# A change to a kernel

A Trainium2 kernel in raw Bass. Each change is traced through the code before it is run; then its result is given, and at the end why.

## The inputs

The reference program's inputs, by name, type and shape:

~~~text
x: float32 [6250, 256]
src: int32 [100000]
dst: int32 [100000]
L0_gnn_W1: float32 [256, 256]
L0_gnn_b1: float32 [256]
L0_gnn_W2: float32 [256, 256]
L0_gnn_b2: float32 [256]
L0_ffn_W_gat: float32 [256, 16]
L0_ffn_att_src: float32 [4, 4]
L0_ffn_att_dst: float32 [4, 4]
L0_ffn_b_gat: float32 [16]
L0_ffn_ln_gamma: float32 [16]
L0_ffn_ln_beta: float32 [16]
L0_ffn_W1: float32 [4, 256, 512]
L0_ffn_b1: float32 [4, 512]
L0_ffn_W2: float32 [4, 512, 256]
L0_ffn_b2: float32 [4, 256]
L0_ffn_edge_index: int32 [2, 131072]
~~~

## The kernel

This version passes the check below. Parts that the changes do not touch are left out, as marked.

~~~python
import concourse.bass as bass
from concourse import mybir
from contextlib import ExitStack
import itertools
F32, BF16, F16, I32 = mybir.dt.float32, mybir.dt.bfloat16, mybir.dt.float16, mybir.dt.int32
ALU = mybir.AluOpType
ACT = mybir.ActivationFunctionType
AX = mybir.AxisListType.X
RMAX = bass.bass_isa.ReduceOp.max
P = 128
N = 6250
D = 256
DC = D // P
NT = (N + P - 1) // P
# ... lines 15 to 21 left out
SETS = 4
# ... lines 23 to 25 left out
WIN = P
# ... lines 27 to 58 left out
def plan_layer1():
    build, apply, hist = {}, {}, {}
    step, chunk, done, closed = 0, 0, 0, {}
    free, current, queue = [0, 0], None, []
    for k in range(G1):
# ... lines 64 to 76 left out
        if current is None and queue and closed[queue[0]] < k:
            current, done = queue.pop(0), 0
# ... lines 79 to 94 left out
BUILD_IN, APPLY_IN, HIST_IN = plan_layer1()
# ... lines 96 to 101 left out
AGGC = N + WIN + (-(N + WIN)) % P
EF = 131072
FT = EF // P
HEADS, NE = 4, 4
# ... lines 106 to 108 left out
PIECES = 3
VAL = HE + HEADS
BT = 4
FG = FT // BT
ST = 2
TT = ST * BT
FSTEPS = FT // TT
STEPS = 76
FI = STEPS // SETS
FM = STEPS * ST
H0, H1 = 576, 800
# ... lines 120 to 127 stand in the diff
WORD = 0x40000000
EPS = 1e-5
# ... lines 130 to 132 left out
def program(nc, x, src, src_rest, dst, dst_rest, w1, b1, w2, b2, w_gat, att_src, att_dst, b_gat,
# ... lines 134 to 138 left out
    dest_tab = nc.dram_tensor("dest_tab", (AGGC, PIECES * 2 * HEADS), BF16).ap()
    yx_dram = nc.dram_tensor("yx_dram", (NT, P, (NE + 1) * D), F32).ap()
    held = []
    with ExitStack() as top:
# ... lines 143 to 173 left out
        node.update(e_self=sb("e_self", [P, NT, HEADS]), cnt=sb("same_cnt", [P, NT]),
                    top=node_part(4 * HEADS).rearrange("p (a b h) -> p a b h", a=2, b=2),
# ... lines 176 to 220 left out
        self.eng, self.sem, self.n = eng, sem, 0
# ... lines 222 to 243 left out
    def sem(name):
        held.append(nc.alloc_semaphore(name))
        return held[-1]
    return sem
class Sorter:
# ... lines 249 to 259 left out
    def vector_steps(self, dve):
# ... lines 261 to 267 left out
        def exchange(j):
            nonlocal count, cur
            lo, hi = halves(key[cur], j)
            to_lo, to_hi = halves(key[1 - cur], j)
            v.tensor_tensor(to_lo, lo, hi, ALU.min)
            v.tensor_tensor(to_hi, lo, hi, ALU.max).then_inc(self.stage_done, 1)
# ... lines 274 to 285 left out
        def change():
            nonlocal changes, cur, count
            dve.sem_inc(self.ready, 1)
# ... lines 289 to 297 left out
        for level in range(1, self.COL + 1):
# ... lines 299 to 303 left out
            elif level == self.COL - 1:
                lo, hi = halves(key[cur], level)
# ... lines 306 to 334 left out
    def before(self, n):
# ... lines 336 to 342 left out
def prologue(g, src, src_rest, dst, dst_rest):
    nc, x_sb, iota, ident = g["nc"], g["x_sb"], g["iota"], g["ident"]
    src_i, dst_left, nrel, row_i = g["src_i"], g["dst_left"], g["nrel"], g["row_i"]
    with ExitStack() as c:
        def sb(name, shape, dt=F32):
            return c.enter_context(nc.sbuf_tensor(name, shape, dt))
        sem = semaphores(nc, g["held"])
# ... lines 350 to 369 left out
        scale = sb("scale", [P, NT])
# ... lines 371 to 376 left out
        S = {n: sem("s_" + n) for n in names}
# ... lines 378 to 396 left out
        def _(pool):
# ... lines 398 to 416 left out
            first = dst_left[0:1, :]
# ... lines 418 to 535 left out
        def _(act):
            A = nc.scalar
# ... lines 538 to 563 left out
            for t in range(NT):
                if t % 3 == 2:
                    continue
                A.activation(x_sb[:, t, :], x_sb[:, t, :], ACT.Identity, bias=shift[:, t:t + 1],
                             scale=scale[:, t:t + 1]).then_inc(S["ta"], 1)
# ... lines 569 to 589 left out
        self.idx, self.gath, self.oh, self.summed, self.add, self.ch = (
            sem(f"left_{n}") for n in ("idx", "gath", "oh", "sum", "add", "ch"))
# ... lines 592 to 645 left out
def aggregate1(g):
    nc, agg, iota, row_i = g["nc"], g["agg"], g["iota"], g["row_i"]
    x_sb, a_buf, a_tab = g["x_sb"], g["a_buf"], g["a_tab"]
    with ExitStack() as c:
# ... lines 650 to 652 left out
        def sem(name):
            return sem_of(f"{name}_1")
# ... lines 655 to 671 left out
        cleared, applied, stored = sem("cleared"), sem("applied"), sem("stored")
# ... lines 673 to 694 left out
        def _(act):
            A = nc.scalar
# ... lines 697 to 797 left out
        def _(pe):
            t_ = nc.tensor
            for k in range(G1):
# ... lines 801 to 818 left out
                if k in APPLY_IN:
                    a, first, end = APPLY_IN[k]
# ... lines 821 to 839 left out
def transform(g):
# ... lines 841 to 845 left out
    with ExitStack() as c:
        sem = semaphores(nc, g["held"])
# ... lines 848 to 850 left out
        stored = sem("t_st")
# ... lines 852 to 871 left out
        def _(act):
            for t in range(NT):
                act.wait_ge(t_lin, t + 1)
                nc.scalar.activation(x_sb[:, t, :], lin[:, t % B, :], ACT.Relu,
                                     scale=g["rs_out"][:, t:t + 1]).then_inc(t_hid, 1)
# ... lines 877 to 889 left out
def aggregate2(g, node):
# ... lines 891 to 897 left out
    with ExitStack() as c:
# ... lines 899 to 901 left out
        def sem(name):
            return sem_of(f"{name}_2")
# ... lines 904 to 956 left out
        def _(act):
            A = nc.scalar
# ... lines 959 to 994 left out
        def _(dve):
# ... lines 996 to 1009 left out
            def unpack(step):
                word = sorter.result[:, :].bitcast(I32).rearrange("q (r p) -> q p r", p=P)
                spare = g["key"][0] if sorter.result is g["key"][1] else g["key"][1]
# ... lines 1013 to 1023 left out
                dve.sem_inc(hused, 2)
# ... lines 1025 to 1027 left out
                dve.sem_inc(s_row, 1)
# ... lines 1029 to 1038 left out
                dve.sem_inc(s_far, 1)
# ... lines 1040 to 1051 left out
            for k in range(G2 + 1):
                if k in apply_add_in:
# ... lines 1054 to 1056 left out
                    before = adds_before(k) - 1 - DC
                    for h in range(DC):
                        dve.wait_ge(added, before + h)
# ... lines 1060 to 1127 left out
def finish_nodes(g, node, node_tab, dest_tab, yx_dram, w_gat, att_src, att_dst, expert, expert_in):
# ... lines 1129 to 1135 left out
    with ExitStack() as c:
        def sb(name, shape, dt=F32):
            return c.enter_context(nc.sbuf_tensor(name, shape, dt))
        sem = semaphores(nc, g["held"])
# ... lines 1140 to 1149 left out
        real = sb("real", [P, 2])
        top = node["top"]
        z = sb("z_g", [P, NT, HEADS])
        spare = sb("spare_g", [P, PIECES * 2 * HEADS], BF16)
# ... lines 1154 to 1159 left out
        S = {n: sem("n_" + n) for n in
             ("w",
              "small",
              "ex",
              "mm",
# ... lines 1165 to 1172 left out
              "tr",
              "xt",
# ... lines 1175 to 1185 stand in the diff
            with nc.allow_non_contiguous_dma(reason="2048 biases, once"):
                sp.dma_start(expert["b1"][:, :], eb1.rearrange("e (c p) -> p (e c)", p=P)).then_inc(S["small"], 16)
            sp.dma_start(expert["b2"][:, :, :], eb2.partition_broadcast(P)).then_inc(S["small"], 16)
            for k in range(NB):
                t = (k + 1) * TB
                sp.wait_ge(S["x1"], t)
                sp.dma_start(yx_dram[k * TB:t, :, NE * D:(NE + 1) * D].rearrange("t p d -> p t d"),
# ... lines 1193 to 1199 stand in the diff
            sp.wait_ge(S["small"], 32)
            sp.wait_ge(S["x1st"], 16 * NB)
            sp.wait_ge(S["ex"], 16 * (NE + 1))
            sp.wait_ge(S["st"], 48)
        @b.gpsimd
        def _(pool):
            nc.gpsimd.memset(real[:, 0:1], 1.0).then_inc(S["real"], 1)
            pool.wait_ge(S["real"], 1)
# ... lines 1208 to 1216 stand in the diff
                                           top[:, 0, :, :].rearrange("p a h -> p (a h)"), P, RMAX).then_inc(S["all"], 1)
        @b.vector
# ... lines 1219 to 1225 stand in the diff
                step(v.tensor_copy(h[:, at, :], ps_h[k % 2][:, 0:TB * HE].rearrange("p (t v) -> p t v", t=TB)))
                dve.sem_inc(S["hc"], 1)
# ... lines 1228 to 1237 left out
            for k in range(NB):
                for t in range(k * TB, (k + 1) * TB + 2):
                    if t < (k + 1) * TB:
                        dve.wait_ge(S["mm"], t + 1)
# ... lines 1242 to 1254 left out
                dve.sem_inc(S["var"], 1)
# ... lines 1256 to 1260 left out
                dve.sem_inc(S["ab"], 1)
            features(NB - 2)
            features(NB - 1)
            dve.wait_ge(S["real"], 2)
# ... lines 1265 to 1271 left out
            dve.sem_inc(S["top"], 1)
            dve.wait_ge(S["all"], 1)
# ... lines 1274 to 1277 left out
            dve.sem_inc(S["tab"], 1)
# ... lines 1279 to 1281 left out
            dve.sem_inc(S["z"], 1)
# ... lines 1283 to 1287 left out
        def _(act):
            A = nc.scalar
            for k in range(NB + 1):
                if k >= 1:
                    for t in range((k - 1) * TB, k * TB):
                        act.wait_ge(S["tr"], t + 1)
                        A.activation(xt[:, :, t * P:(t + 1) * P],
                                     ps_t[t % 2][:, 0:D].rearrange("p (c n) -> p c n", c=DC), ACT.Copy).then_inc(S["xt"], 1)
                if k < NB:
                    at = slice(k * TB, (k + 1) * TB)
                    act.wait_ge(S["var"], k + 1)
                    A.activation(root[:, at], dev[:, at], ACT.Sqrt).then_inc(S["root"], 1)
                    act.wait_ge(S["ab"], k + 1)
                    for t in range(k * TB, (k + 1) * TB):
                        A.activation(xn[:, t % (2 * TB), :], x_sb[:, t, :], ACT.Identity, bias=shift[:, t:t + 1],
                                     scale=dev[:, t:t + 1]).then_inc(S["xn"], 1)
            act.wait_ge(S["z"], 1)
            A.activation(node["e_self"][:, :, :], z[:, :, :], ACT.Exp).then_inc(S["e"], 1)
        @b.tensor
        def _(pe):
            mm = nc.tensor.matmul
# ... lines 1309 to 1318 left out
            for k in range(NB + 1):
                if k < NB:
                    for t in range(k * TB, (k + 1) * TB):
# ... lines 1322 to 1326 left out
                        last.then_inc(S["mm"], 1)
# ... lines 1328 to 1341 left out
def own_guards(nc, held, node, ident, iota, tile_base, ed, node_tab, dest_tab):
    as_, ad, top = node["as_"], node["ad"], node["top"]
    with ExitStack() as c:
        def sb(name, shape, dt=F32):
            return c.enter_context(nc.sbuf_tensor(name, shape, dt))
        sem = semaphores(nc, held)
# ... lines 1348 to 1394 left out
        def _(act):
            def stage(k, L, n):
                act.wait_ge(L["max"], n + 1)
                nc.scalar.activation(idx[:, :], ed["src_i"][:, bass.ds(k * BT, BT)], ACT.Copy).then_inc(L["idx"], 1)
# ... lines 1399 to 1407 left out
        def _(dve):
# ... lines 1409 to 1430 left out
            with cond(dve):
# ... lines 1432 to 1434 left out
                dve.sem_inc(L["max"], 1)
                with dve.Fori(0, FG) as k:
                    terms(k, L)
                    v.tensor_copy(rel[:, :], ed["rel"][:, bass.ds(k * BT, BT)]).then_inc(L["rel"], 1)
                    w = dve.value_load(ed["win_i"][0:1, bass.ds(k, 1)], min_val=0, max_val=N)
                    maximum(k, L, k, w)
                with left(dve):
                    L = loops[1]
                    dve.sem_inc(L["max"], 1)
# ... lines 1444 to 1450 left out
                dve.sem_inc(g_fin, 1)
# ... lines 1452 to 1467 left out
                dve.sem_inc(g_z, 1)
# ... lines 1469 to 1499 left out
def gat_edges(nc, xt, node, ident, iota_bf, tile_base, ed, node_tab, dest_tab, yx_dram,
              b_gat, ln_gamma, ln_beta, expert, out):
    with ExitStack() as c:
# ... lines 1503 to 1506 left out
        def sem(name, ctx=c):
            return ctx.enter_context(nc.semaphore(name))
        sums = sb("sums", [PIECES * VAL, AGGC])
        y_keep = sb("y_keep", [P, KEEP, NE * D])
        hid = [sb(f"ehid{s}", [P, FC, P]) for s in range(2)]
        ps_h = [pb(f"ps_eh{s}") for s in range(2)]
        ps_y = [pb(f"ps_ey{s}") for s in range(2)]
# ... lines 1514 to 1519 stand in the diff
            win = [sb(f"ewin{s}", [P, ST, W], BF16, m) for s in range(SETS)]
# ... lines 1521 to 1528 left out
            y_sb = y_keep[:, KEEP - 1, :].rearrange("p (e d) -> p e d", e=NE)
# ... lines 1530 to 1532 left out
            S = {n: sem("e_" + n, m) for n in
                 ("id",
# ... lines 1535 to 1544 left out
                  "ev",
# ... lines 1546 to 1548 left out
                  "ymm",
                  "y",
                  "yst",
                  "yfree")}
            gath = [sem(f"e_gath{s}", m) for s in range(SETS)]
            winl = [sem(f"e_winl{s}", m) for s in range(SETS)]
            L = {n: sem("l_" + n, m) for n in
                 ("idx", "gath", "win", "oh", "t", "tcopy", "ad", "z", "e", "row", "val", "sum", "ev", "zc", "vc", "half")}
            b = m.enter_context(nc.Block())
# ... lines 1558 to 1571 stand in the diff
                        with sp.Fori(0, NT) as t:
                            sp.wait_ge(L["ev"], k * NT + t + 1)
                            for g in range(ST):
                                sp.dma_start(win[0][:, g, :], dest_tab[bass.ds(t * P, P), :]).then_inc(L["win"], 16)
            def gathers(s, done):
                for t in range(TT):
                    nc.gpsimd.indirect_dma_start(nrow[s][:, t, :], None, node_tab, bass.IndirectOffsetOnAxis(
                        ap=idx[s][:, t:t + 1], axis=0)).then_inc(done, 16)
            @b.gpsimd
            def _(pool):
                def body(i, steps):
                    for s in range(steps):
                        pool.wait_ge(S["idx"], i * SETS + s + 1)
                        pool.nop(nofuse=True)
                        gathers(s, gath[s])
# ... lines 1587 to 1595 left out
            def _(act):
                A = nc.scalar
                def stage(j, s, done):
                    A.activation(idx[s][:, :], ed["src_i"][:, bass.ds(j * TT, TT)], ACT.Copy).then_inc(done, 1)
                def windows(j, s):
                    for g in range(ST):
                        w = act.value_load(ed["win_i"][0:1, bass.ds(j * ST + g, 1)], min_val=0, max_val=N)
                        act.dma_start(win[s][:, g, :], dest_tab[bass.ds(w, WIN), :]).then_inc(winl[s], 16)
                def turned(j, s):
                    act.wait_ge(S["t"], j + 1)
                    act.wait_ge(S["ad"], j + SETS - 1)
                    A.activation(oh_t[s % 2][:, :, :].rearrange("p t e -> p (t e)"), ps_t[:, :],
                                 ACT.Copy).then_inc(S["tcopy"], 1)
                def weights(j, s):
                    act.wait_ge(S["z"], j + 2)
                    A.activation(val[s % 2][:, :, HE:VAL], z[s % 2][:, :, :], ACT.Exp).then_inc(S["e"], 1)
                def gelu(n, e):
                    act.wait_ge(S["h"], n + 1)
                    act.wait_ge(S["ymm"], n + 1)
                    for f in range(FC):
# ... lines 1616 to 1622 stand in the diff
                            act.wait_ge(S["row"], j + 1)
                            act.wait_ge(S["ad"], j + SETS)
# ... lines 1625 to 1631 stand in the diff
                            weights(j + 1, (s + 1) % SETS)
# ... lines 1633 to 1644 stand in the diff
                        act.wait_ge(L["ev"], k * NT + 1)
                        stage(k, 0, L["idx"])
                        with act.Fori(0, NT) as t:
                            act.wait_ge(L["t"], k * NT + t + 1)
                            A.activation(oh_t[0][:, :, :].rearrange("p t e -> p (t e)"), ps_t[:, :],
                                         ACT.Copy).then_inc(L["tcopy"], 1)
                            act.wait_ge(L["z"], k * NT + t + 1)
                            A.activation(val[0][:, :, HE:VAL], z[0][:, :, :], ACT.Exp).then_inc(L["e"], 1)
            @b.vector
            def _(dve):
                v = nc.vector
                dve.sem_inc(S["y"], 2)
# ... lines 1657 to 1663 stand in the diff
                        last = v.tensor_scalar(oh[s][:, t, :], iota_bf[:, :], ed["rel"][:, bass.ds(j * TT + t, 1)], None,
                                               ALU.is_equal)
                    last.then_inc(S["oh"], 1)
                def exponents(s, chain, n, done):
# ... lines 1668 to 1678 left out
                    v.tensor_scalar(zz, zz, CAP, None, ALU.min).then_inc(done, 1)
                def weighted(s, chain, n, row, done):
# ... lines 1681 to 1693 left out
                    v.tensor_tensor(piece[h][:, :, 2, :], rest[:, :, :], piece[h][:, :, 1, :], ALU.subtract).then_inc(done, 1)
                row0 = {S["row"]: 2, L["row"]: 1}
                def evacuate(j, s):
                    dve.wait_ge(S["used"], j + SETS + 1)
                    for g in range(ST):
                        k = j * ST + g
                        dve.wait_ge(S["ev"], k + 2 * ST)
                        w = dve.value_load(ed["win_i"][0:1, bass.ds(k, 1)], min_val=0, max_val=N)
# ... lines 1702 to 1709 stand in the diff
                    else:
                        to = y_keep[:, bass.ds(tile - NOUT, 1), e * D:(e + 1) * D].rearrange("p a d -> p (a d)")
                    v.tensor_tensor(to, ps_y[e % 2][:, 0:D], b2[:, e, :], ALU.add).then_inc(S["y"], 1)
                def step_exponents(i, j, s):
# ... lines 1714 to 1720 stand in the diff
                        dve.wait_ge(S["used"], j + SETS - 1)
                        weighted(s, S["vch"], j, S["row"], S["val"])
                        if not last or s + 3 < SETS:
                            onehots(j + 3, (s + 3) % SETS)
                        if not first or s > 0:
# ... lines 1726 to 1750 stand in the diff
                    dve.sem_inc(L["ev"], 1)
                    with dve.Fori(0, FSTEPS) as k:
                        with dve.Fori(0, NT) as t:
                            n = k * NT + t
                            dve.wait_ge(L["ev"], n + 1)
                            v.tensor_scalar(left_rel[:, :], ed["left"][:, bass.ds(k * TT, TT)],
                                            tile_base[:, bass.ds(t, 1)], None, ALU.subtract).then_inc(L["oh"], 1)
# ... lines 1758 to 1773 left out
                            last.then_inc(L["ev"], 1)
            @b.tensor
            def _(pe):
                mm = nc.tensor.matmul
                pe.sem_inc(S["used"], SETS)
                pe.sem_inc(S["ad"], SETS)
                pe.sem_inc(S["tcopy"], 1)
                pe.sem_inc(S["hh"], 2)
                pe.sem_inc(S["ymm"], 2)
                def turn(s, done):
                    for t in range(TT):
                        last = nc.tensor.transpose(ps_t[:, t * P:(t + 1) * P], oh[s][:, t, :], ident_bf[:, :])
                    last.then_inc(done, 1)
                def destinations(s, half, done):
# ... lines 1788 to 1790 left out
                    last.then_inc(done, 1)
                def add_up(s, half, done):
# ... lines 1793 to 1797 left out
                    last.then_inc(done, 1)
# ... lines 1799 to 1802 left out
                def step_destinations(i, j, s):
                    pe.wait_ge(S["tcopy"], j + 2)
                    pe.wait_ge(winl[s], (i + 1) * (16 * ST))
                    pe.wait_ge(S["z"], j + 1)
                    destinations(s, s % 2, S["ad"])
                def step_sums(j, s):
                    pe.wait_ge(S["val"], j + 1)
                    pe.wait_ge(S["ev"], j * ST + ST)
                    add_up(s, s % 2, S["used"])
                def up(tile, n, e):
                    pe.wait_ge(S["hh"], n + 1)
                    for f in range(FC):
                        for h in range(DC):
                            last = mm(ps_h[e % 2][:, f * P:(f + 1) * P], w1[:, h, e, f * P:(f + 1) * P],
                                      xt[:, h, bass.ds(tile * P, P)], start=(h == 0), stop=(h == DC - 1), skip_group_check=True)
                    last.then_inc(S["h"], 1)
                def down(n, e):
                    pe.wait_ge(S["hh"], n + 3)
                    pe.wait_ge(S["y"], n + 1)
                    for f in range(FC):
# ... lines 1823 to 1850 stand in the diff
                        with pe.Fori(0, NT) as t:
                            n = k * NT + t
# ... lines 1853 to 1855 left out
                            pe.wait_ge(L["win"], (n + 1) * (16 * ST))
# ... lines 1857 to 1859 left out
        route(nc, c, sb, pb, sem, sums, xt, y_keep, hid, ps_h, ps_y, expert, ed["room"], node, ident, node_tab, yx_dram,
              b_gat, ln_gamma, ln_beta, out)
def route(nc, c, sb, pb, sem, sums, xt, y_keep, hid, ps_h, ps_y, expert, room, node, ident, node_tab, yx_dram,
          b_gat, ln_gamma, ln_beta, out):
# ... lines 1864 to 1869 stand in the diff
    w1, w2, b1, b2 = (expert[n] for n in ("w1", "w2", "b1", "b2"))
    S = sb("S", [P, NT, VAL])
# ... lines 1872 to 1878 left out
    gate = sb("r_gate", [P, NT, NE])
# ... lines 1880 to 1883 left out
    assert Q * TG == NOUT and TG * NX <= FA * P and FA <= NOUT + KEEP
    yx = [a.rearrange("p (a d) -> p a d", d=NX) for a in
          (xt_flat[:, 0:TG * NX], xt_flat[:, AGGC:AGGC + TG * NX], room[:, 0:TG * NX])]
    CUT = 9
    x_at = [a.rearrange("p (a d) -> p a d", d=D) for a in
            (xt_flat[:, TG * NX:TG * NX + CUT * D], xt_flat[:, AGGC + TG * NX:AGGC + TG * NX + CUT * D],
             room[:, TG * NX:TG * NX + (KEEP + NDIR - 2 * CUT) * D])]
    assert TG * NX + CUT * D <= FA * P and CUT <= KEEP <= 2 * CUT
# ... lines 1892 to 1897 left out
    r_par, r_ch, r_tr, r_red, r_act, r_actd = (sem(f"r_{n}") for n in ("parl", "ch", "tr", "red", "act", "actd"))
    r_in = [sem(f"r_in{s}") for s in range(F)]
# ... lines 1900 to 1913 stand in the diff
            done[0] += 1
            dve.wait_ge(r_ymm, n + 1)
            if n < UK:
                v.tensor_tensor(y_keep[:, tile - NOUT, e * D:(e + 1) * D], ps_y[n % 2][:, 0:D], b2[:, e, :],
                                ALU.add).then_inc(r_y, 1)
                return
            if n > UK:
                dve.wait_ge(r_dir, n - UK)
            v.tensor_tensor(part[n % 2][:, :], ps_y[n % 2][:, 0:D], b2[:, e, :], ALU.add).then_inc(r_y, 1)
            dve.wait_ge(r_y, n + 1)
            x = x_late(tile - NOUT)
# ... lines 1925 to 1931 stand in the diff
            four = lambda a: a.rearrange("p t (h e) -> p t h e", h=HEADS)
# ... lines 1933 to 2014 left out
            step(v.tensor_tensor(gate[:, :, :], gate[:, :, :], cnt[:, :, :], ALU.mult))
            step(v.tensor_reduce(mean[:, :, 0], gate[:, :, :], AX, ALU.add))
            step(v.reciprocal(mean[:, :, 1], mean[:, :, 0]))
            step(v.tensor_tensor(gate[:, :, :], gate[:, :, :], mean[:, :, 1].unsqueeze(2).to_broadcast([P, NT, NE]), ALU.mult))
# ... lines 2019 to 2046 stand in the diff
    def _(sp):
        for n, a in enumerate((b_gat, ln_gamma, ln_beta)):
            sp.dma_start(par[:, n, :], a.partition_broadcast(P)).then_inc(r_par, 16)
# ... lines 2050 to 2079 stand in the diff
            for e in range(2):
                pool.wait_ge(r_kadd, k * 3 + e + 1)
                nc.gpsimd.tensor_tensor(x_late(k), x_late(k), y[:, e * D:(e + 1) * D], ALU.add).then_inc(r_kadd, 1)
            if k + 1 in (CUT, KEEP):
                first = 0 if k + 1 == CUT else CUT
# ... lines 2085 to 2090 stand in the diff
        A = nc.scalar
        def gelu(n):
            e = n % NE
            act.wait_ge(r_h, n + 1)
            if n >= 2:
                act.wait_ge(r_ymm, n - 1)
            for f in range(FC):
                last = A.activation(hid[n % 2][:, f, :], ps_h[n % 2][:, f * P:(f + 1) * P], ACT.Gelu,
                                    bias=b1[:, e * FC + f:e * FC + f + 1])
            last.then_inc(r_hh, 1)
        def weigh_kept(k):
            if NOUT + k >= FA:
                act.wait_ge(r_y, (NOUT + k - FA + 1) * NE)
# ... lines 2104 to 2109 stand in the diff
                A.activation(same[:, :, :], same[:, :, :], ACT.Exp).then_inc(r_actd, 1)
            elif i == 2:
# ... lines 2112 to 2129 stand in the diff
        def up(n):
            tile, e = FA + n // NE, n % NE
            if n >= 2:
                pe.wait_ge(r_hh, n - 1)
            for f in range(FC):
                for h in range(DC):
                    last = mm(ps_h[n % 2][:, f * P:(f + 1) * P], w1[:, h, e, f * P:(f + 1) * P],
                              xt[:, h, tile * P:(tile + 1) * P], start=(h == 0), stop=(h == DC - 1), skip_group_check=True)
            last.then_inc(r_h, 1)
        def down(n):
            pe.wait_ge(r_hh, n + 1)
            if n >= 2:
                pe.wait_ge(r_y, n - 1)
            for f in range(FC):
                last = mm(ps_y[n % 2][:, 0:D], hid[n % 2][:, f, :], w2[:, n % NE, f, :], start=(f == 0),
                          stop=(f == FC - 1), skip_group_check=True)
            last.then_inc(r_ymm, 1)
# ... lines 2147 to 2170 left out
    cut = EFULL * P
# ... lines 2172 to 2195 left out
~~~

## The check

Each version is built for the chip and then run in the instruction-level simulator with its race detector on. The run must end, and the outputs must be finite and agree with the reference within bounds. A version can fail by a data race, a semaphore race, a deadlock, NaN or inf, wrong values, a read of memory that it has not written, or a refusal by the build. The simulator fills memory that was never written with NaN and refuses most reads of bytes that still belong to an earlier tile. The race detector takes semaphore waits and drains, with what follows from them, as order. Queue order serves between TensorE's matmuls and transposes, except in the row-tile case below; on another engine it does not order a compute instruction's write after an earlier compute instruction's read, whatever the distance. It also counts as data races, when nothing orders them, two engines on one PSUM bank and 32-partition quadrant, reads included; two matmuls from different row tiles of one tiling mode into one bank and quadrant; and two Pool instructions in which different Q7 cores both read or both write the same 16 partitions, the cores being counted from each operand's start partition. A wait on an engine's compute instruction covers its earlier compute instructions. Most reads of SBUF or PSUM bytes last written under another tensor's name are refused, padding included.

## Change 1, to the kernel above

~~~diff
--- before.py
+++ after.py
@@ -120,8 +120,10 @@
 NHE = (H1 - H0) // HC
 assert FI * SETS == STEPS and NHE * HC == H1 - H0
 EP = 2
-FA = STEPS * EP // NE
-NOUT, KEEP = 28, 13
+LOOPED = STEPS * EP // NE
+EXTRA = (0, 9)
+FA = LOOPED + len(EXTRA)
+NOUT, KEEP = 30, 13
 NDIR = NT - NOUT - KEEP
 BITS = 13
 SAME = 1 << BITS
@@ -1175,11 +1177,13 @@
               "h",
               "hc",
               "row",
-              "top", "all", "z", "e", "tab", "st", "real")}
+              "top", "all", "z", "e", "tab", "st", "real", "pad")}
         b = c.enter_context(nc.Block())
         @b.sync
         def _(sp):
             ew1, eb1, ew2, eb2 = expert_in
+            sp.wait_ge(S["pad"], 1)
+            sp.dma_start(dest_tab[NT * P:AGGC, :], spare[:, :]).then_inc(S["st"], 16)
             sp.dma_start(wg[:, :, :], w_gat.rearrange("(c p) n -> p c n", p=P)).then_inc(S["w"], 16)
             sp.dma_start(att[:, 0, :], att_src.rearrange("h e -> (h e)").partition_broadcast(P)).then_inc(S["w"], 16)
             sp.dma_start(att[:, 1, :], att_dst.rearrange("h e -> (h e)").partition_broadcast(P)).then_inc(S["w"], 16)
@@ -1193,7 +1197,6 @@
                              x_sb[:, k * TB:t, :]).then_inc(S["x1st"], 16)
             sp.wait_ge(S["row"], 2 * NB)
             sp.dma_start(node_tab.rearrange("(t p) v -> p t v", p=P), row[:, :, :]).then_inc(S["st"], 16)
-            sp.dma_start(dest_tab[NT * P:AGGC, :], spare[:, :]).then_inc(S["st"], 16)
             sp.wait_ge(S["tab"], 1)
             sp.dma_start(dest_tab[0:NT * P, :].rearrange("(t p) v -> p t v", p=P),
                          dest[:, :, :, :].rearrange("p t c h -> p t (c h)")).then_inc(S["st"], 16)
@@ -1208,9 +1211,9 @@
             nc.gpsimd.affine_select(out=real[:, 0:1], in_=real[:, 0:1], compare_op=ALU.is_ge, fill=0.0,
                                     base=NREST - 1, pattern=[[0, 1]], channel_multiplier=-1).then_inc(S["real"], 1)
             ew1, _, ew2, _ = expert_in
-            pool.wait_ge(S["mm"], NT)
             for e in range(NE):
                 pool.dma_start(expert["w1"][:, :, e, :], ew1[e, :, :].rearrange("(c p) f -> p c f", p=P)).then_inc(S["ex"], 16)
+            pool.wait_ge(S["mm"], NT)
             pool.dma_start(expert["w2"][:, :, :, :], ew2.rearrange("e (c p) d -> p e c d", p=P)).then_inc(S["ex"], 16)
             pool.wait_ge(S["top"], 1)
             nc.gpsimd.partition_all_reduce(top[:, 1, :, :].rearrange("p a h -> p (a h)"),
@@ -1219,7 +1222,7 @@
         def _(dve):
             v = nc.vector
             step = Chain(dve, S["ch"])
-            v.memset(spare[:, :], 0.0)
+            v.memset(spare[:, :], 0.0).then_inc(S["pad"], 1)
             def features(k):
                 at = slice(k * TB, (k + 1) * TB)
                 dve.wait_ge(S["h"], k + 1)
@@ -1514,6 +1517,7 @@
         w1, w2, b1, b2 = (expert[n] for n in ("w1", "w2", "b1", "b2"))
         with ExitStack() as m:
             W = PIECES * 2 * HEADS
+            PER_LOOP = SETS * EP // NE
             ident_bf = sb("ident_bf", [P, P], BF16, m)
             idx = [sb(f"eidx{s}", [P, TT], I32, m) for s in range(SETS)]
             nrow = [sb(f"nrow{s}", [P, TT, VAL], F32, m) for s in range(SETS)]
@@ -1558,14 +1562,15 @@
             @b.sync
             def _(sp):
                 sp.sem_inc(S["yfree"], NE)
-                with sp.Fori(0, NOUT) as i:
-                    for e in range(NE):
-                        n = i * NE + e
-                        sp.wait_ge(S["y"], n + 3)
-                        sp.dma_start(yx_dram[bass.ds(i, 1), :, e * D:(e + 1) * D].rearrange("a p d -> (a p) d"),
-                                     y_sb[:, e, :]).then_inc(S["yst"], 16)
-                        sp.wait_ge(S["yst"], (n + 1) * 16)
-                        sp.sem_inc(S["yfree"], 1)
+                for lo, hi, before in ((0, EXTRA[1] * PER_LOOP, NE), (EXTRA[1] * PER_LOOP, NOUT, 2 * NE)):
+                    with sp.Fori(lo, hi) as i:
+                        for e in range(NE):
+                            n = i * NE + e
+                            sp.wait_ge(S["y"], n + before + 3)
+                            sp.dma_start(yx_dram[bass.ds(i, 1), :, e * D:(e + 1) * D].rearrange("a p d -> (a p) d"),
+                                         y_sb[:, e, :]).then_inc(S["yst"], 16)
+                            sp.wait_ge(S["yst"], (n + 1) * 16)
+                            sp.sem_inc(S["yfree"], 1)
                 left = sp.value_load(ed["left_i"][0:1, 0:1], min_val=0, max_val=1)
                 with sp.If(left > 0):
                     with sp.Fori(0, FSTEPS) as k:
@@ -1616,7 +1621,10 @@
                         last = A.activation(hid[e % 2][:, f, :], ps_h[e % 2][:, f * P:(f + 1) * P], ACT.Gelu,
                                             bias=b1[:, e * FC + f:e * FC + f + 1])
                     last.then_inc(S["hh"], 1)
-                def body(i, last=False):
+                def extra(x):
+                    for e in range(NE):
+                        gelu(EXTRA[x] * SETS * EP + x * NE + e, e)
+                def body(i, before, last=False):
                     for s in range(SETS):
                         j = i * SETS + s
                         if not last or s + 3 < SETS:
@@ -1625,7 +1633,7 @@
                             stage(j + 3, (s + 3) % SETS, S["idx"])
                             windows(j + 3, (s + 3) % SETS)
                         for p in range(EP):
-                            gelu(j * EP + p, (s * EP + p) % NE)
+                            gelu(j * EP + p + before, (s * EP + p) % NE)
                         if not last or s + 2 < SETS:
                             turned(j + 2, (s + 2) % SETS)
                         if not last or s + 1 < SETS:
@@ -1633,12 +1641,16 @@
                 for j in range(3):
                     stage(j, j, S["idx"])
                     windows(j, j)
+                extra(0)
                 turned(0, 0)
                 turned(1, 1)
                 weights(0, 0)
-                with act.Fori(0, FI - 1) as i:
-                    body(i)
-                body(FI - 1, last=True)
+                with act.Fori(0, EXTRA[1]) as i:
+                    body(i, NE)
+                extra(1)
+                with act.Fori(EXTRA[1], FI - 1) as i:
+                    body(i, 2 * NE)
+                body(FI - 1, 2 * NE, last=True)
                 left = act.value_load(ed["left_i"][0:1, 0:1], min_val=0, max_val=1)
                 with act.If(left > 0):
                     with act.Fori(0, FSTEPS) as k:
@@ -1657,7 +1669,6 @@
                 dve.sem_inc(S["row"], 1)
                 dve.sem_inc(S["z"], 1)
                 v.tensor_copy(ident_bf[:, :], ident[:, :]).then_inc(S["id"], 1)
-                v.memset(sums[:, :], 0.0).then_inc(S["ev"], 2 * ST)
                 def onehots(j, s):
                     dve.wait_ge(S["used"], j + 1)
                     for t in range(TT):
@@ -1702,8 +1713,8 @@
                         to = sums[:, bass.ds(w, WIN)]
                         v.tensor_tensor(to, to, ps_sum[s % 2][0:PIECES * VAL, g * WIN:(g + 1) * WIN],
                                         ALU.add).then_inc(S["ev"], 1)
-                def output(n, e, tile=None):
-                    dve.wait_ge(S["ymm"], n + 3)
+                def output(n, e, before, tile=None):
+                    dve.wait_ge(S["ymm"], n + before + 3)
                     if tile is None:
                         dve.wait_ge(S["yfree"], n + 1)
                         to = y_sb[:, e, :]
@@ -1714,7 +1725,14 @@
                     dve.wait_ge(gath[s], (i + 1) * (16 * TT))
                     dve.wait_ge(S["ad"], j + SETS + 1)
                     exponents(s, S["zch"], j, S["z"])
-                def body(i, first=False, last=False, keep=False):
+                def extra(x):
+                    n = EXTRA[x] * SETS * EP
+                    if x:
+                        for p in range(EP):
+                            output(n - EP + p, NE - EP + p, x * NE)
+                    for e in range(NE):
+                        output(n + e, e, x * NE, LOOPED + x)
+                def body(i, before, first=False, last=False, keep=False, fresh=False):
                     for s in range(SETS):
                         j = i * SETS + s
                         dve.wait_ge(S["e"], j + 1)
@@ -1726,25 +1744,31 @@
                             evacuate(j - 1, (s - 1) % SETS)
                         if not last or s + 1 < SETS:
                             step_exponents(i if s + 1 < SETS else i + 1, j + 1, (s + 1) % SETS)
-                        if not first or s > 0:
-                            tile = i * (SETS * EP // NE) + (s - 1) * EP // NE
+                        if not first and not fresh or s > 0:
+                            tile = i * PER_LOOP + (s - 1) * EP // NE
                             for p in range(EP):
-                                output((j - 1) * EP + p, ((s - 1) * EP + p) % NE,
+                                output((j - 1) * EP + p, ((s - 1) * EP + p) % NE, before,
                                        tile if keep and s > 0 or keep == 2 else None)
                 for j in range(3):
                     onehots(j, j)
+                v.memset(sums[:, :], 0.0).then_inc(S["ev"], 2 * ST)
                 step_exponents(0, 0, 0)
-                body(0, first=True)
-                KI = NOUT // (SETS * EP // NE)
-                with dve.Fori(1, KI) as i:
-                    body(i)
-                body(KI, keep=1)
+                extra(0)
+                body(0, NE, first=True)
+                KI = NOUT // PER_LOOP
+                with dve.Fori(1, EXTRA[1]) as i:
+                    body(i, NE)
+                extra(1)
+                body(EXTRA[1], 2 * NE, fresh=True)
+                with dve.Fori(EXTRA[1] + 1, KI) as i:
+                    body(i, 2 * NE)
+                body(KI, 2 * NE, keep=1)
                 with dve.Fori(KI + 1, FI - 1) as i:
-                    body(i, keep=2)
-                body(FI - 1, last=True, keep=2)
+                    body(i, 2 * NE, keep=2)
+                body(FI - 1, 2 * NE, last=True, keep=2)
                 evacuate(STEPS - 1, SETS - 1)
                 for p in range(EP):
-                    output((STEPS - 1) * EP + p, ((SETS - 1) * EP + p) % NE, FA - 1)
+                    output((STEPS - 1) * EP + p, ((SETS - 1) * EP + p) % NE, 2 * NE, LOOPED - 1)
                 left = dve.value_load(ed["left_i"][0:1, 0:1], min_val=0, max_val=1)
                 with dve.If(left > 0):
                     dve.wait_ge(S["ev"], FM + 2 * ST)
@@ -1823,28 +1847,37 @@
                         last = mm(ps_y[e % 2][:, 0:D], hid[e % 2][:, f, :], w2[:, e, f, :], start=(f == 0),
                                   stop=(f == FC - 1), skip_group_check=True)
                     last.then_inc(S["ymm"], 1)
-                def body(i, first=False, last=False):
+                def extra(x):
+                    n = EXTRA[x] * SETS * EP + x * NE
+                    for e in range(NE):
+                        up(LOOPED + x, n + e, e)
+                        if x or e >= EP:
+                            down(n + e - EP, (e - EP) % NE)
+                def body(i, before, last=False):
                     for s in range(SETS):
                         j = i * SETS + s
                         for p in range(EP):
-                            up(i * (SETS * EP // NE) + s * EP // NE, j * EP + p, (s * EP + p) % NE)
-                            if not first or s > 0:
-                                down((j - 1) * EP + p, ((s - 1) * EP + p) % NE)
+                            n = j * EP + p + before
+                            up(i * PER_LOOP + s * EP // NE, n, (s * EP + p) % NE)
+                            down(n - EP, ((s - 1) * EP + p) % NE)
                         if not last or s + 2 < SETS:
                             step_turn(j + 2, (s + 2) % SETS)
                         if not last or s + 1 < SETS:
                             step_destinations(i if s + 1 < SETS else i + 1, j + 1, (s + 1) % SETS)
                         step_sums(j, s)
+                extra(0)
                 pe.wait_ge(S["id"], 1)
                 step_turn(0, 0)
                 step_turn(1, 1)
                 step_destinations(0, 0, 0)
-                body(0, first=True)
-                with pe.Fori(1, FI - 1) as i:
-                    body(i)
-                body(FI - 1, last=True)
+                with pe.Fori(0, EXTRA[1]) as i:
+                    body(i, NE)
+                extra(1)
+                with pe.Fori(EXTRA[1], FI - 1) as i:
+                    body(i, 2 * NE)
+                body(FI - 1, 2 * NE, last=True)
                 for p in range(EP):
-                    down((STEPS - 1) * EP + p, ((SETS - 1) * EP + p) % NE)
+                    down((STEPS - 1) * EP + p + 2 * NE, ((SETS - 1) * EP + p) % NE)
                 left = pe.value_load(ed["left_i"][0:1, 0:1], min_val=0, max_val=1)
                 with pe.If(left > 0):
                     with pe.Fori(0, FSTEPS) as k:
@@ -1864,6 +1897,7 @@
     TG = 2
     F = 3
     Q = NOUT // TG
+    assert Q % F == 0
     NX = (NE + 1) * D
     U = (NT - FA) * NE
     UK = (NOUT + KEEP - FA) * NE
@@ -1900,14 +1934,21 @@
     r_out = [sem(f"r_out{s}") for s in range(F)]
     r_add, r_dir, r_dout = sem("r_add"), sem("r_dir"), sem("r_dout")
     r_xk, r_kmul, r_kadd, r_kout = sem("r_xk"), sem("r_kmul"), sem("r_kadd"), sem("r_kout")
+    r_pmul, r_padd = sem("r_pmul"), sem("r_padd")
     r_h, r_hh, r_ymm, r_y = sem("r_h"), sem("r_hh"), sem("r_ymm"), sem("r_y")
     asked = {}
+    stored = [(0, n) for n in range(Q // F * TG)]
+    kept = [(1, k) for k in range(KEEP)]
+    POOLED = []
+    while stored or kept:
+        POOLED += stored[:TG] + kept[:TG]
+        stored, kept = stored[TG:], kept[TG:]
     b = c.enter_context(nc.Block())
     @b.vector
     def _(dve):
         v = nc.vector
         step = Chain(dve, r_ch)
-        done = [0]
+        done, spent = [0], [-8.0]
         def output():
             n = done[0]
             tile, e = FA + n // NE, n % NE
@@ -1925,7 +1966,7 @@
             v.scalar_tensor_tensor(x, part[n % 2][:, :], gate[:, tile, e:e + 1], x, ALU.mult, ALU.add).then_inc(r_dir, 1)
         def ask():
             dve.sem_inc(r_act, 1)
-            asked[len(asked) + 1] = done[0]
+            asked[len(asked) + 1] = done[0] + (1 if spent[0] > 1.7 else 0)
         def gates():
             e_self, h, ad = node["e_self"], node["h"], node["ad"]
             bc = lambda a: a.unsqueeze(3).to_broadcast([P, NT, HEADS, NE])
@@ -2019,28 +2060,27 @@
             ask()
             yield 1.5
         def combine():
-            for q in range(Q):
+            for n, q in enumerate(q for q in range(Q) if q % F != F - 1):
                 dve.wait_ge(r_in[q % F], (q // F + 1) * 16)
                 for e in range(NE):
                     for a in range(TG):
                         if e > 0:
-                            dve.wait_ge(r_add, q * (NE * TG) + (e - 1) * TG + a + 1)
+                            dve.wait_ge(r_add, n * (NE * TG) + (e - 1) * TG + a + 1)
                         x = yx[q % F][:, a, NE * D:NX]
                         v.scalar_tensor_tensor(x, yx[q % F][:, a, e * D:(e + 1) * D], gate[:, q * TG + a, e:e + 1], x,
                                                ALU.mult, ALU.add).then_inc(r_add, 1)
                         yield 0.55
-        spent = -8.0
         for cost in gates():
-            spent += cost
-            if spent >= 3.4 and done[0] < UK:
+            spent[0] += cost
+            if spent[0] >= 3.1 and done[0] < UK:
                 output()
-                spent = 0.0
+                spent[0] = 0.0
         dve.wait_ge(r_xk, 48)
         for cost in combine():
-            spent += cost
-            if spent >= 2.9 and done[0] < U:
+            spent[0] += cost
+            if spent[0] >= 2.4 and done[0] < U:
                 output()
-                spent = 0.0
+                spent[0] = 0.0
         while done[0] < U:
             output()
     @b.sync
@@ -2050,30 +2090,31 @@
         sp.dma_start(same_row[:, :], node_tab[N - 1, :].partition_broadcast(P)).then_inc(r_par, 16)
         def load(q):
             sp.dma_start(yx[q % F], yx_dram[q * TG:(q + 1) * TG, :, :].rearrange("a p d -> p a d")).then_inc(r_in[q % F], 16)
-        for q in range(F):
+        for q in range(F - 1):
             load(q)
         for i, x in enumerate(x_at):
             lo, hi = NOUT + i * CUT, min(NOUT + (i + 1) * CUT, NT)
             sp.dma_start(x, yx_dram[lo:hi, :, NE * D:NX].rearrange("a p d -> p a d")).then_inc(r_xk, 16)
-        for q in range(Q):
-            sp.wait_ge(r_add, (q + 1) * (NE * TG))
+        mine = [q for q in range(Q) if q % F != F - 1]
+        for n, q in enumerate(mine):
+            sp.wait_ge(r_add, (n + 1) * (NE * TG))
             sp.dma_start(out[q * (TG * P):(q + 1) * (TG * P), :].rearrange("(a p) d -> p a d", p=P),
                          yx[q % F][:, :, NE * D:NX]).then_inc(r_out[q % F], 16)
-            if q >= 1 and q - 1 + F < Q:
-                sp.wait_ge(r_out[(q - 1) % F], ((q - 1) // F + 1) * 16)
-                load(q - 1 + F)
+            if n >= 1 and n + 1 < len(mine):
+                was = mine[n - 1]
+                sp.wait_ge(r_out[was % F], (was // F + 1) * 16)
+                load(mine[n + 1])
         for i in range(NDIR):
             sp.wait_ge(r_dir, (i + 1) * NE)
             t = NOUT + KEEP + i
             rows = min(N - t * P, P)
             sp.dma_start(out[t * P:t * P + rows, :], x_late(KEEP + i)[0:rows, :]).then_inc(r_dout, 16)
-        for s in range(F):
-            sp.wait_ge(r_out[s], len(range(s, Q, F)) * 16)
+        for s in range(F - 1):
+            sp.wait_ge(r_out[s], Q // F * 16)
         sp.wait_ge(r_dout, 16 * NDIR)
     @b.gpsimd
     def _(pool):
-        pool.wait_ge(r_xk, 48)
-        for k in range(KEEP):
+        def add_kept(k):
             y = y_keep[:, k, :]
             pool.wait_ge(r_kmul, (k + 1) * NE)
             nc.gpsimd.tensor_tensor(y[:, 0:2 * D], y[:, 0:2 * D], y[:, 2 * D:4 * D], ALU.add).then_inc(r_kadd, 1)
@@ -2085,6 +2126,30 @@
                 pool.wait_ge(r_kadd, (k + 1) * 3)
                 pool.dma_start(out[(NOUT + first) * P:(NOUT + k + 1) * P, :].rearrange("(a p) d -> p a d", p=P),
                                x_at[first // CUT][:, 0:k + 1 - first, :]).then_inc(r_kout, 16)
+        def add_stored(n):
+            i, a = divmod(n, TG)
+            q, y = i * F + F - 1, yx[F - 1][:, a, :]
+            x = y[:, NE * D:NX]
+            pool.wait_ge(r_pmul, (n + 1) * NE)
+            nc.gpsimd.tensor_tensor(y[:, 0:2 * D], y[:, 0:2 * D], y[:, 2 * D:4 * D], ALU.add).then_inc(r_padd, 1)
+            for e in range(2):
+                pool.wait_ge(r_padd, n * 3 + e + 1)
+                nc.gpsimd.tensor_tensor(x, x, y[:, e * D:(e + 1) * D], ALU.add).then_inc(r_padd, 1)
+            if a == TG - 1:
+                pool.wait_ge(r_padd, (n + 1) * 3)
+                pool.dma_start(out[q * (TG * P):(q + 1) * (TG * P), :].rearrange("(a p) d -> p a d", p=P),
+                               yx[F - 1][:, :, NE * D:NX]).then_inc(r_out[F - 1], 16)
+                pool.wait_ge(r_out[F - 1], (i + 1) * 16)
+                if q + F < Q:
+                    pool.dma_start(yx[F - 1], yx_dram[(q + F) * TG:(q + F + 1) * TG, :, :]
+                                   .rearrange("a p d -> p a d")).then_inc(r_in[F - 1], 16)
+        pool.dma_start(yx[F - 1], yx_dram[(F - 1) * TG:F * TG, :, :].rearrange("a p d -> p a d")).then_inc(r_in[F - 1], 16)
+        pool.wait_ge(r_xk, 48)
+        for kind, n in POOLED:
+            if kind:
+                add_kept(n)
+            else:
+                add_stored(n)
         pool.wait_ge(r_kout, 32)
     @b.scalar
     def _(act):
@@ -2104,6 +2169,14 @@
             for e in range(NE):
                 y = y_keep[:, k, e * D:(e + 1) * D]
                 A.activation(y, y, ACT.Copy, scale=gate[:, NOUT + k, e:e + 1]).then_inc(r_kmul, 1)
+        def weigh_stored(n):
+            i, a = divmod(n, TG)
+            if a == 0:
+                act.wait_ge(r_in[F - 1], (i + 1) * 16)
+            for e in range(NE):
+                y = yx[F - 1][:, a, e * D:(e + 1) * D]
+                t = (i * F + F - 1) * TG + a
+                A.activation(y, y, ACT.Copy, scale=gate[:, t, e:e + 1]).then_inc(r_pmul, 1)
         def answer(i):
             act.wait_ge(r_act, i)
             if i == 1:
@@ -2112,18 +2185,25 @@
                 A.activation(mean[:, :, 2], mean[:, :, 1], ACT.Sqrt).then_inc(r_actd, 1)
             elif i == 3:
                 A.activation(gate[:, :, :], sc[:, :, :], ACT.Exp).then_inc(r_actd, 1)
-        kept = None
+        todo = None
         for n in range(U):
             gelu(n)
             for i, before in asked.items():
                 if before + 1 == n:
                     answer(i)
                     if i == 4:
-                        kept = 0
-            if kept is not None and kept < KEEP:
-                weigh_kept(kept)
-                kept += 1
-        assert kept == KEEP
+                        todo = list(POOLED)
+            if todo:
+                kind, k = todo.pop(0)
+                if kind:
+                    weigh_kept(k)
+                else:
+                    weigh_stored(k)
+        for kind, k in todo:
+            if kind:
+                weigh_kept(k)
+            else:
+                weigh_stored(k)
     @b.tensor
     def _(pe):
         mm = nc.tensor.matmul
~~~

### Trace

1. The diff in order:
- Constants: LOOPED=38, EXTRA=(0,9), FA=40, NOUT=30, hence NDIR=6.
- `finish_nodes`: semaphore `pad`; the pad store of `spare` moves first on SP; the four w1 loads move above Pool's wait on `S["mm"]`.
- `gat_edges` SP: the y store loop splits at tile 18.
- ACT, DVE and PE: `extra(0)` and `extra(1)` compute tiles 38 and 39; counts gain `before`; the memset of `sums` moves down.
- `route`: `asked` may shift by one; slot `yx[2]` moves from DVE and SP to ACT and Pool, with `r_pmul` and `r_padd`; cost thresholds change.

2. Shapes. Q=15 and 15%3=0, Q*TG=30. TG*NX=2560; 2560+9*256=4864, within FA*P=5120. `up` in `route` starts at tile 40, column 5120, beyond the overlaid part. The third x area holds 13+6-18=1 tile, fewer than before. U=36, UK=12. Kept indices: looped tiles 30..37 take 0..7, extras take 8 and 9, route outputs take 10..12. They are disjoint.

3. Does the pad store read written bytes? `v.memset(spare...).then_inc(S["pad"], 1)` leads the DVE block and SP waits for it. `S["st"]` still gets three DMAs and is waited at 48, so every transfer is counted.

4. Can the early w1 DMA hit live bytes? The final wait `16 * (NE + 1)` on `S["ex"]` covers all five loads. The allocation of `expert["w1"]` is left out. Nothing printed places it over a live tensor, and w2, which stays behind the wait, has its own name. This remains unseen.

5. PE numbering. `extra(0)`: up 0, up 1, up 2, down 0, up 3, down 1. `body(0, 4)` begins with n=4: up 4, down 2 with expert (-2)%4=2. `body(8)` ends at up 75, down 73. `extra(1)`: n=72+4=76, up 76, down 74 with expert 2, ending with up 79, down 77. `body(9, 8)`: n=80, down 78. Last up is 159; the tail does down 158 and 159. Each index occurs once, and its parity agrees with e%2.

6. ACT numbering. Gelu does 0..3, then 4..75, then `EXTRA[1]*8+4+e`=76..79, then 80..159. With `hh` starting at 2, `up(n)` waiting n+1 means gelu n-2 has freed `ps_h`. `gelu(n)` waiting `ymm` n+1 means down n-2 has freed `hid`.

7. DVE numbering. `output(e, e, 0, 38)` waits ymm e+3, meaning down e. Loop n=0 with before=4 waits 7, meaning down 4. `extra(1)` first does 70 and 71 with before=4 (77, 78: downs 74, 75), then 72+e with before=4 (79+e: downs 76+e). `fresh` skips s=0 in body 9, whose two outputs were just made. At s=1, n=72 with before=8 waits 83, meaning down 80. The last call waits for down 159 at tile 37, keep slot 7. Body 15 with keep=1: s=0 is tile 29 and goes to `y_sb`; s=1 is tile 30. All match.

8. Does the store loop agree? n=71 waits y>=78, global output 75 with two initial counts. n=72 waits 83, global 80. `yfree` runs on n alone: DVE waits n+1 against an initial 4, hence store n-4. Extras do not touch `y_sb`.

9. Do the extras deadlock? At the start PE needs only gelu 0..3 and initial y=2 for downs 0 and 1, then turns and destinations. ACT's gelu 3 needs ymm>=4, supplied by down 1; then `turned(0)` lets destination 0 run. DVE's `step_exponents(0, 0, 0)` needs that destination, then outputs 0 and 1, which releases PE's down 2 and 3. At the second extra, gelu 78 needs down 76, which needs y>=77: output 74, loop n=70. DVE makes it after down 74, and its `yfree>=71` needs store 66, whose wait is y>=73, already met by output 70. The chain moves.

10. Memset of `sums`: it still gives 2*ST=4 to `ev`, and the first evacuation waits `k + 2 * ST`=4. Its reader stays behind it.

11. `asked` shifted by one: ACT answers after gelu d+2 at most. That needs down d, needing y>=d-1, while DVE has already made d outputs. No loop forms. An output resets `spent` while adding one to `done`, so recorded positions never fall. Each answer stays below U.

12. SP and DVE in `route`. `mine`=0,1,3,4,...,12,13. At n=1 SP waits slot 0's store and loads q=3; at n=2 slot 1 and q=4; at n=8 was=10 and load 13, both slot 1. DVE waits `(q // F + 1) * 16`. `r_add` runs n*8, 80 in all. Slots 0 and 1 each end at 5*16, as the final waits ask.

13. Slot 2. Pool loads q=2; ACT waits `r_in[2]`, scales four y blocks (`r_pmul` +4 per tile). Tile t=(3i+2)*2+a: 4,5 first, 28,29 last. Pool waits (n+1)*4, adds halves, then waits n*3+1 and n*3+2 before the two adds, and (n+1)*3 before the store. Only after `r_out[2]` does it reload. ACT's writes precede it through `r_pmul`; Pool's reads through `r_padd`. The Trainium skill says only the full DMA increment means landed data, and consecutive Pool instructions order nothing between cores; these waits respect both. Operands are SBUF F32, legal for ACT and Pool.

14. Order of work: POOLED alternates two stored, two kept for five rounds, then kept 10,11,12: 23 items. Pool and ACT walk the same list. Stored 2 needs the reload, which Pool issues straight after stored 1, before kept 0. Kept 12 needs r_y>=12, thus gelu 11; it is item 22, so at least 22 gelus after the answer position. Leftovers run after the loop.

15. Does DVE still meet the late outputs? n=12 is tile 43, x index 13, after `r_xk` 48; `r_dir` reaches 24=NDIR*4. This also agrees with SP's waits.

16. Weighing: the riskiest new access is Pool's reload of `yx[2]`, closed by `pool.wait_ge(r_out[F - 1], (i + 1) * 16)` after the `r_padd` wait. The early w1 load rests on unseen placement, and so does the total of semaphores with three more names. No printed line produces a fault, so a pass is the forecast.

Verdict before the run: it passes the check (chance of passing: 80 in 100).

### Result

The version passed the check.

## Why change 1 passed

A near version deadlocked:

~~~text
DeadlockException: Deadlock detected!
simulate(): machine quiescent with 46 timeline(s) still parked — deadlock:
  core 0 I-24661: parked on SemWait { wait: SyncWait { sync_type: semaphore, id: 101, ant_name: Some("e_idx"), wait_mode: sem_ge_reg, wait_value: None, wait_reg: Some("Pool_tmp_24658") }, receive_overhead_ns: 8 }
  core 0 I-24825: parked on SemWait { wait: SyncWait { sync_type: semaphore, id: 103, ant_name: Some("e_t"), wait_mode: sem_ge_imm, wait_value: Some(1), wait_reg: None }, receive_overhead_ns: 4 }
[cut]
~~~

From that version to this one:

~~~diff
--- before.py
+++ after.py
@@ -1642,8 +1642,8 @@
                     stage(j, j, S["idx"])
                     windows(j, j)
+                extra(0)
                 turned(0, 0)
                 turned(1, 1)
                 weights(0, 0)
-                extra(0)
                 with act.Fori(0, EXTRA[1]) as i:
                     body(i, NE)
@@ -2091,5 +2091,5 @@
         def load(q):
             sp.dma_start(yx[q % F], yx_dram[q * TG:(q + 1) * TG, :, :].rearrange("a p d -> p a d")).then_inc(r_in[q % F], 16)
-        for q in range(F):
+        for q in range(F - 1):
             load(q)
         for i, x in enumerate(x_at):
@@ -2144,4 +2144,5 @@
                     pool.dma_start(yx[F - 1], yx_dram[(q + F) * TG:(q + F + 1) * TG, :, :]
                                    .rearrange("a p d -> p a d")).then_inc(r_in[F - 1], 16)
+        pool.dma_start(yx[F - 1], yx_dram[(F - 1) * TG:F * TG, :, :].rearrange("a p d -> p a d")).then_inc(r_in[F - 1], 16)
         pool.wait_ge(r_xk, 48)
         for kind, n in POOLED:
~~~

The start-up order across ACT and PE could most easily have broken. PE now runs `extra(0)` before `step_turn(0, 0)`. Inside it, `up(LOOPED + x, n + e, e)` for n=2 waits `pe.wait_ge(S["hh"], n + 1)`, that is 3. PE itself adds only 2, so the third count must come from ACT's gelu 0.

In this version ACT calls `extra(0)` before `turned(0, 0)`. Gelu 0 and 1 bring `hh` to 4, so ups 2 and 3 and downs 0 and 1 run. Downs 0 and 1 bring `ymm` to 4, so gelu 3 runs. PE then reaches `step_turn(0, 0)`, which raises `S["t"]` for ACT.

The near version had `turned(0, 0)` first. ACT waited for `S["t"]` at 1, while PE waited in up 2 for gelu 0, which stood behind that wait. The message prints I-24825 parked on `e_t` with value 1, which matches `act.wait_ge(S["t"], j + 1)` at j=0. The Pool wait on `e_idx` likely follows: ACT had staged only three index sets, and Pool's s=3 needs 4. PE's own wait is not in the printed part.

The rule comes from the code: each engine runs its stream in order, and these waits formed a cycle. The other hunks move the first load of `yx[2]` from SP to Pool; no printed wait ties them to this deadlock.

On a chip. No chip run of this version is shown, and a pass in the simulator leaves that open.

The trace in hindsight. Step 9 decided it: it set PE's `extra(0)` against ACT's gelus and then `turned(0)`. One phrase there is false: "PE needs only gelu 0..3". Within `extra(0)`, up 2 and down 0 wait `hh` at 3, and up 3 and down 1 wait 4, so PE needs gelu 0 and 1 alone. The chain still holds, since gelu 3 needs `ymm` at 4 from down 1.

Step 16 names the reload of `yx[2]` as the riskiest access; the near run broke at the order step 9 had tested. The result settles, for this check, the doubts about the early w1 load in step 4 and the semaphore total in step 16. Step 4 rested on left-out placement, and step 11's "Each answer stays below U" on gate costs that are mostly left out.

To carry over. When a prologue of handshaked work is put in front of a pipeline on several engines, compare its place in each engine's stream and follow the first wait that the initial counts do not cover. Here, with PE's `extra(0)` ahead of its turns, PE's third `up` needed ACT's first gelu and its fourth the second, so those two gelus had to precede ACT's wait for PE's turn.
